# A change to a kernel

A Trainium2 kernel in raw Bass for eight cores. Each change is traced through the code before it is run; then its result is given, and at the end why.

## The inputs

From the reference program:

~~~python
kernel_name = 'mk_xattn_ffn_d1_seqx_r8_83caf0'
~~~

The reference program's inputs, by name, type and shape, before any split over the cores:

~~~text
x: float32 [32, 64, 512]
ctx_4096: float32 [32, 64, 512]
L0_xattn_Wq: float32 [512, 64]
L0_xattn_Wk: float32 [512, 64]
L0_xattn_Wv: float32 [512, 64]
L0_xattn_Wo: float32 [64, 512]
L0_xattn_bo: float32 [64]
L0_xattn_g: float32 [1, 64, 1]
L0_ffn_U_top: float32 [512, 64]
L0_ffn_S_top: float32 [64]
L0_ffn_Vh_top: float32 [64, 512]
L0_ffn_U_tail: float32 [512, 448]
L0_ffn_S_tail: float32 [448]
L0_ffn_Vh_tail: float32 [448, 512]
L0_ffn_U_tail_r: float32 [512, 4]
L0_ffn_S_tail_r: float32 [4]
L0_ffn_Vh_tail_r: float32 [4, 512]
L0_ffn_alpha: float32 [64]
L0_ffn_beta: float32 [64]
L0_ffn_D: float32 [4]
L0_ffn_R: float32 [4, 4]
L0_ffn_bias: float32 [512]
~~~

## The kernel

This version passes the check below. Parts that the changes do not touch are left out, as marked.

~~~python
from contextlib import ExitStack
import numpy as np
import concourse.bass as bass
from concourse import mybir
ALU = mybir.AluOpType
ACT = mybir.ActivationFunctionType
AX = mybir.AxisListType
F32 = mybir.dt.float32
F32R = mybir.dt.float32r
P = 128
CORES = 8
BATCH, C, N = 32 // CORES, 64, 512
HEADS, DH = 8, 64
HID = HEADS * DH
PAIRS = BATCH // 2
TILES = HID // P
CHUNKS = N // P
UNITS = BATCH * CHUNKS
R_TOP, R_INT = 64, 4
R_TILES = N // P
SCALE = float(DH) ** -0.5
LN_EPS = 1e-5
NORM_EPS = 1e-12
BANK = 512
R_GROUPS = (0, 32, 64)
R_ROWS = R_GROUPS[-1] + R_INT
COL_G, COL_BO, COL_S = 0, C, 2 * C
COL_ALPHA, COL_BETA, COLS = COL_S + R_TILES, COL_S + R_TILES + 1, COL_S + R_TILES + 2
R4_V, R4_U, R4_R, R4_S, R4_D = 0, N, 2 * N, 2 * N + R_ROWS, 2 * N + R_ROWS + 1
R4_COLS = R4_D + 1
def ordered(steps):
    names = [step.rstrip("0123456789") for step in steps.split()]
    return [(name, int(step[len(name):])) for name, step in zip(names, steps.split())]
TENSOR_ORDER = ordered("""
    warm_up0 k_logit0 warm_up1 k_turn0 k_logit1 k_turn1 q_logit0 vo_product0 k_turn2 q_shift0 k_logit2 q_shift1
    k_turn3 q_logit1 k_turn4 k_logit3 q_shift2 q_shift3 k_turn5 q_turn0 q_logit2 q_turn1 k_turn6 k_logit4 q_turn2
    k_turn7 q_logit3 q_turn3 m_product0 m_product1 q_turn4 k_turn8 k_logit5 q_logit4 k_turn9 m_product2 m_product3
    k_turn10 q_turn5 k_logit6 k_turn11 q_logit5 q_turn6 g_product0 k_turn12 q_turn7 k_logit7 k_turn13 o_all0 o_all1
    o_all2 o_all3 k_turn14 q_logit6 k_turn15 q_turn8 rank_left0 m_product4 m_product5 m_product6 m_product7 q_turn9
    o_turn0 q_logit7 q_turn10 g_product1 q_turn11 w_product0 w_product1 w_product2 w_product3 w_product4 w_product5
    w_product6 w_product7 w_product8 w_product9 w_product10 w_product11 x1_turn0 q_turn12 o_part1 q_turn13
    w_product12 o_turn1 q_turn14 w_product13 w_product14 w_product15 q_turn15 o_part2 o_part3 o_turn2 x1_turn1
    ffn_all0 o_turn3 ffn_all1 ffn_all2 ffn_all3 ffn_half0 x1_turn2 x1_turn3 ffn_half1 ffn_half2 ffn_half3 ffn_half4
    ffn_half5 ffn_half6 ffn_half7
""")
SCALAR_ORDER = ordered("""
    k_exponent0 k_exponent1 k_copy0 k_copy1 k_exponent2 k_exponent3 k_copy2 q_exponent0 q_exponent1 k_copy3
    k_exponent4 k_exponent5 vo_scale0 vo_scale1 k_copy4 q_exponent2 q_exponent3 k_copy5 q_copy0 k_exponent6
    k_exponent7 q_copy1 k_copy6 v_sum0 q_exponent4 q_copy2 k_copy7 k_exponent8 k_exponent9 q_copy3 v_centre0 v_sum1
    q_exponent5 q_exponent6 k_copy8 q_copy4 u_high0 k_copy9 k_exponent10 k_exponent11 q_exponent7 k_copy10 q_copy5
    m_copy0 u_high1 k_copy11 q_exponent8 k_exponent12 q_copy6 k_exponent13 k_copy12 q_copy7 rank_sum0 k_copy13
    q_exponent9 q_exponent10 k_exponent14 k_exponent15 v_centre1 v_high0 k_copy14 o_copy0 k_copy15 q_exponent11
    rank_right0 v_high1 q_copy8 v_sum2 v_sum3 v_centre2 v_centre3 q_copy9 m_copy1 v_high2 q_copy10 v_high3 u_high2
    u_high3 o_square0 q_exponent12 q_exponent13 w_high0 q_exponent14 q_copy11 q_copy12 w_high2 q_exponent15 o_copy1
    q_copy13 o_square1 x1_high0 q_copy14 q_copy15 w_high3 o_copy2 o_square2 o_copy3 o_square3 x1_high1 x1_high2
    x1_high3
""")
VECTOR_ORDER = ordered("""
    k_maximum0 k_maximum1 x_stats0 x_moments0 x_variance0 x_normal0 k_maximum2 k_maximum3 q_maximum0 q_maximum1
    q_total0 k_maximum4 k_maximum5 q_total1 q_inverse0 x_stats1 q_maximum2 q_maximum3 singular0 q_inverse1
    x_moments1 k_maximum6 k_maximum7 q_total2 q_total3 x_variance1 q_inverse2 q_inverse3 rank_scale0 q_maximum4
    q_maximum5 q_subtract4 q_subtract5 k_maximum8 k_maximum9 q_total4 k_inverse0 singular1 q_inverse4 q_maximum6
    q_maximum7 q_subtract6 q_subtract7 x_normal1 singular2 q_total5 offset0 q_total6 k_maximum10 q_inverse5
    k_maximum11 q_inverse6 q_maximum8 q_maximum9 q_subtract8 q_subtract9 q_total7 q_inverse7 k_maximum12 k_maximum13
    q_maximum10 gain0 q_maximum11 g_normal0 q_total8 q_inverse8 rank_scale1 q_subtract10 k_maximum14 k_maximum15
    q_total9 q_subtract11 rank_basis0 rank_basis1 rank_core0 q_inverse9 rank_core1 q_total10 q_maximum12 q_inverse10
    q_maximum13 rank_split0 q_subtract12 q_subtract13 q_total11 u_low0 rank_rest0 q_inverse11 rank_split1
    q_maximum14 u_low1 u_low2 u_low3 ssq_total0 q_total12 ssq_clamp0 w_low0 q_inverse12 o_gain0 k_inverse1
    q_maximum15 g_normal1 o_scale0 q_subtract14 q_subtract15 q_total13 q_total14 q_inverse13 w_high1 w_low1
    x1_stats0 q_inverse14 q_total15 w_low2 q_inverse15 ssq_total1 x1_bias0 x1_moments0 o_gain1 ssq_clamp1 residual1
    w_low3 x1_variance0 ssq_total2 ssq_clamp2 o_gain2 x1_stats1 ssq_total3 ssq_clamp3 o_gain3 x1_low1 residual2
    residual3 y_sum0 x1_stats2 x1_stats3 x1_low2 x1_low3 x1_moments1 x1_bias1 x1_variance1 x1_bias2 x1_bias3 y_sum1
    y_sum2
""")
POOL_ORDER = ordered("""
    x_rstd0 q_norm0 q_norm1 q_norm2 q_norm3 x_rstd1 q_norm4 q_norm5 q_norm6 q_norm7 g_bias0 q_norm8 v_low0 q_norm9
    q_norm10 v_low1 q_norm11 v_low2 v_low3 norm_pow0 q_norm12 residual0 g_bias1 q_norm13 q_norm14 q_norm15 x1_low0
    norm_pow1 x1_rstd0 norm_pow2 norm_pow3 x1_rstd1
""")
WARM_UPS = 8, 4
SHIFTED = 4
WHOLE_TURNS = 9
TAIL_PARTS = 4
def key_unit(k):
    return 2 * (k // (2 * TILES)) + k % 2, k % (2 * TILES) // 2
def query_unit(v):
    return 2 * (v // (2 * CHUNKS)) + v % 2, v % (2 * CHUNKS) // 2
def rows_of(b):
    return slice(b % 2 * C, (b % 2 + 1) * C)
def half(h):
    return slice(h * N // 2, (h + 1) * N // 2)
FIRST_C, FIRST_WK, FIRST_X, FIRST_WQ = range(4)
WK_PARTS = (slice(0, P), slice(P, HID))
def tail_part(n):
    return (0, 0, range(CHUNKS)) if n == 0 else (1, n - 1, (range(2), range(2, 3), range(3, 4))[n - 1])
def span(js):
    return slice(js[0] * P, (js[-1] + 1) * P)
def xattn_ffn(nc, first, second, vo_w, ctx_t, cols, r4, bias, v_t, u_t, x_t, out):
    es = ExitStack()
    with es:
        def sb(name, shape, dt=F32):
            return es.enter_context(nc.sbuf_tensor(name, shape, dt))
        def sem(name):
            return es.enter_context(nc.semaphore(name))
        def bank(name):
            return es.enter_context(nc.psum_tensor(name, [P, BANK], F32))
        ps_kl = [bank("ps_kl0"), bank("ps_kl1")]
        ps_kt = es.enter_context(nc.psum_tensor("ps_kt", [P, 2, BANK], F32))
        ps_q = [bank("ps_q0"), bank("ps_q1")]
        ps_qt = bank("ps_qt")
        ps_mo = bank("ps_mo")
        ident = sb("ident", [P, P])
        ident_r = sb("ident_r", [P, P], F32R)
        minus_half = sb("minus_half", [P, 2 * CHUNKS])
        scratch = sb("scratch", [P, 1])
        wk_sb = sb("wk_sb", [P, HID])
        wq_sb = sb("wq_sb", [P, HID])
        vo_sb = sb("vo_sb", [P, TILES, 2, C])
        VO = sb("VO", [P, HEADS, 2, C])
        cols_sb = sb("cols_sb", [P, COLS])
        s_tmp = sb("s_tmp", [R_TOP, 2])
        r4_sb = sb("r4_sb", [R_ROWS, R4_COLS])
        r4_tmp = sb("r4_tmp", [R_ROWS, 2])
        R_r = sb("R_r", [R_ROWS, R_ROWS], F32R)
        Bm_r = sb("Bm_r", [R_ROWS, N], F32R)
        rb_r = sb("rb_r", [R_ROWS, N], F32R)
        vr_r = sb("vr_r", [R_ROWS, N], F32R)
        bias_bc = sb("bias_bc", [P, N])
        g_row = sb("g_row", [P, C])
        bo_row = sb("bo_row", [P, C])
        v_sb = sb("v_sb", [P, R_TILES, N])
        u_sb = sb("u_sb", [P, R_TILES, N])
        v_mean = sb("v_mean", [P, R_TILES])
        vr_mean = sb("vr_mean", [R_ROWS, 1])
        V_hi = sb("V_hi", [P, R_TILES, N], F32R)
        V_lo = sb("V_lo", [P, R_TILES, N], F32R)
        U_hi = sb("U_hi", [P, R_TILES, N], F32R)
        U_lo = sb("U_lo", [P, R_TILES, N], F32R)
        c_in = sb("c_in", [P, PAIRS, N])
        x_nrm = sb("x_nrm", [P, PAIRS, N])
        ctxT = sb("ctxT", [P, BATCH, CHUNKS, C])
        x_pair = sb("x_pair", [P, PAIRS, N])
        xT = sb("xT", [P, PAIRS, N])
        st1 = sb("st1", [P, PAIRS, 6])
        mv1 = sb("mv1", [P, PAIRS, 2])
        var1 = sb("var1", [P, PAIRS])
        rstd1 = sb("rstd1", [P, PAIRS])
# ... lines 148 to 168 left out
        x1T_lo = [sb(f"x1T_lo{p}", [P, N], F32R) for p in range(PAIRS)]
        x1b = [sb(f"x1b{p}", [P, N]) for p in range(PAIRS)]
        st2 = sb("st2", [P, PAIRS, CHUNKS, 6])
        mv2 = sb("mv2", [P, PAIRS, 2])
# ... lines 173 to 175 left out
        with ExitStack() as early:
            ekT = [early.enter_context(nc.sbuf_tensor(f"ekT{b}", [P, CHUNKS, HID], F32)) for b in range(BATCH)]
# ... lines 178 to 185 left out
        vo_zero, vo_mm, vo_ok = sem("vo_zero"), sem("vo_mm"), sem("vo_ok")
        s_ok, g_row_ok, bo_row_ok, r4_ok = sem("s_ok"), sem("g_row_ok"), sem("bo_row_ok"), sem("r4_ok")
        rb_mm, rb_ok, vr_ok = sem("rb_mm"), sem("rb_ok"), sem("vr_ok")
        v_hi_ok, u_hi_ok, u_lo_ok = sem("v_hi_ok"), sem("u_hi_ok"), sem("u_lo_ok")
        v_mean_ok, v_cen_ok, vr_mean_ok = sem("v_mean_ok"), sem("v_cen_ok"), sem("vr_mean_ok")
        v_lo_ok = [sem(f"v_lo_ok{r}") for r in range(R_TILES)]
        core_ok, bm_ok, rank_ok, warm_ok = sem("core_ok"), sem("bm_ok"), sem("rank_ok"), sem("warm_ok")
        x_st, x_mv, x_var, x_rs = sem("x_st"), sem("x_mv"), sem("x_var"), sem("x_rs")
# ... lines 194 to 197 left out
        q_logits, q_max, q_shifted, q_exp = sem("q_logits"), sem("q_max"), sem("q_shifted"), sem("q_exp")
        q_sum, q_rec, q_norm, q_tr, q_less = sem("q_sum"), sem("q_rec"), sem("q_norm"), sem("q_tr"), sem("q_less")
        def sems(name):
            return [sem(f"{name}{p}") for p in range(PAIRS)]
# ... lines 202 to 215 left out
        def columns(n):
            return len(tail_part(n)[2]) * P
        def out_at(n):
            return slice(0, columns(n))
        def turned_at(n):
            return slice(0, N) if n == 0 else slice(N // 2, N // 2 + columns(n))
        def wait(eng, s, value):
            if value > 0:
                eng.wait_ge(s, value)
        def halves(p, h):
            return 2 if p == 0 else 2 * p + h + 1
        def channels(ap):
            return ap.rearrange("p (g c) -> p g c", c=C)
        def heads(ap):
            return ap.rearrange("p (h d) -> p h d", h=HEADS)
        block = es.enter_context(nc.Block())
        @block.sync
        def _(sp):
# ... lines 234 to 238 left out
            sp.dma_start(vo_sb[:], vo_w).then_inc(vo_in, 16)
            sp.dma_start(cols_sb[:], cols).then_inc(cols_in, 16)
            sp.dma_start(ctxT[:], ctx_t).then_inc(ctxT_in, 16)
            sp.dma_start(c_in[:, 1, :], second[:, 0, :]).then_inc(c_landed[1], 16)
            sp.dma_start(x_pair[:, 1, :], second[:, 1, :]).then_inc(x_landed[1], 16)
            sp.dma_start(r4_sb[:], r4).then_inc(r4_in, 16)
            sp.dma_start(v_sb[:], v_t).then_inc(v_in, 16)
            sp.dma_start(u_sb[:], u_t).then_inc(u_in, 16)
            sp.dma_start(bias_bc[:], bias.to_broadcast([P, N])).then_inc(bc_in, 16)
            sp.dma_start(xT[:], x_t).then_inc(xT_in, 16)
            sp.wait_ge(y_ok[0], 1)
            sp.dma_start(out[0], y[0][:]).then_inc(y_out, 16)
            for h in range(2):
                sp.wait_ge(y_ok[1], h + 1)
                sp.dma_start(out[1, :, half(h)], y[1][:, half(h)]).then_inc(y_out, 16)
            sp.wait_ge(y_out, 16 * 3)
        @block.gpsimd
        def _(pool):
            last = [(pool_const, 2)]
            def x_rstd(p):
                pool.wait_ge(x_var, p + 1)
                pool.tensor_tensor(rstd1[:, p:p + 1], var1[:, p:p + 1], minus_half[:, 0:1], ALU.pow).then_inc(x_rs, 1)
                last[0] = (x_rs, p + 1)
            def q_norm_(v):
                pool.wait_ge(q_rec, v + 1)
                wait(pool, q_tr, v - 1)
                pool.tensor_tensor(qn[v % 2][:], eq[v % 3][:], rec_q[:, v, :].unsqueeze(2).to_broadcast([P, HEADS, DH]),
                                   ALU.mult).then_inc(q_norm, 1)
                last[0] = (q_norm, v + 1)
            def v_low(r):
                pool.wait_ge(v_hi_ok, r + 1)
                pool.tensor_tensor(V_lo[:, r, :], v_sb[:, r, :], V_hi[:, r, :], ALU.subtract).then_inc(v_lo_ok[r], 1)
                last[0] = (v_lo_ok[r], 1)
            def norm_pow(n):
                p, at, js = tail_part(n)
                pool.wait_ge(ssq_ok[p], at + 1)
                chunks = slice(js[0], js[-1] + 1)
                pool.tensor_tensor(rnorm[:, p, chunks, :], ssq_c[:, p, chunks, :],
                                   minus_half[:, 0:2 * len(js)].rearrange("p (j b) -> p j b", b=2), ALU.pow).then_inc(rn_ok[p], 1)
                last[0] = (rn_ok[p], at + 1)
            def residual(_):
                pool.wait_ge(xT_in, 16)
                pool.wait_ge(os_ok, 1)
                pool.tensor_tensor(x1T[0][:], o_g[0][:], xT[:, 0, :], ALU.add).then_inc(x1_ok[0], 1)
                last[0] = (x1_ok[0], 1)
            def x1_low(_):
                pool.wait_ge(x1_hi_ok[0], 1)
                pool.tensor_tensor(x1T_lo[0][:], x1T[0][:], x1T_hi[0][:], ALU.subtract).then_inc(x1_lo_ok[0], 1)
                last[0] = (x1_lo_ok[0], 1)
            def g_bias(p):
                pool.wait_ge(bo_row_ok, 1)
                pool.wait_ge(gm_ok, p + 1)
                G = G_sb[:, p, :, :, :].rearrange("p t b o -> p (t b) o")
                pool.tensor_tensor(G, G, bo_row[:].unsqueeze(1).to_broadcast([P, 2 * TILES, C]), ALU.add).then_inc(g_sb, 1)
                last[0] = (g_sb, p + 1)
            def x1_rstd(p):
                pool.wait_ge(var_ok[p], 1)
                pool.tensor_tensor(rstd2[:, p:p + 1], var2[:, p:p + 1], minus_half[:, 0:1], ALU.pow).then_inc(rstd_ok[p], 1)
                last[0] = (rstd_ok[p], 1)
            pool.memset(ident[:], 0.0).then_inc(pool_const, 1)
            pool.memset(minus_half[:], -0.5).then_inc(pool_const, 1)
            pool.wait_ge(pool_const, 1)
            pool.affine_select(out=ident[:], in_=ident[:], compare_op=ALU.not_equal, fill=1.0, base=0,
                               pattern=[[-1, P]], channel_multiplier=1).then_inc(ident_ok, 1)
            pool.memset(VO[:], 0.0).then_inc(vo_zero, 1)
            steps = {"x_rstd": x_rstd, "q_norm": q_norm_, "v_low": v_low, "residual": residual, "norm_pow": norm_pow,
                     "g_bias": g_bias, "x1_low": x1_low, "x1_rstd": x1_rstd}
            for step, i in POOL_ORDER:
                steps[step](i)
        @block.tensor
        def _(pe):
            def k_logit(u):
                p, t = u // TILES, u % TILES
                at = slice(t * P, (t + 1) * P)
                wait(pe, k_exp, 2 * u)
                if u < 2:
                    pe.wait_ge(wk_in[u], 16)
                if t == 0:
                    pe.wait_ge(c_landed[p], 16)
                for b in range(2):
                    last = pe.matmul(ps_kl[b][:], wk_sb[rows_of(b), at], c_in[rows_of(b), p, :], start=True, stop=True)
                last.then_inc(k_logits, 2)
            def k_turn(k):
                if k == 0:
                    pe.wait_ge(ident_ok, 1)
                pe.wait_ge(k_exp, k + 1)
                wait(pe, k_sb, k)
                for j in range(CHUNKS):
                    for h in range(2):
                        r = slice(h * C, (h + 1) * C)
                        last = pe.transpose(ps_kt[:, h, j * C:(j + 1) * C], ek[k % 4][r, j * P:(j + 1) * P], ident[r, r])
                last.then_inc(k_tr, 1)
# ... lines 331 to 344 left out
            def g_product(p):
                pe.wait_ge(m_sb, p + 1)
                for t in range(TILES):
                    for h in range(2):
                        at = t * P + h * DH
                        last = pe.matmul(ps_mo[h * DH:(h + 1) * DH, t * P:(t + 1) * P], M_sb[:, at:at + DH],
                                         VO[:, 2 * t + h, :, :], start=True, stop=True)
                last.then_inc(g_mm, 1)
# ... lines 353 to 367 left out
            def q_shift(v):
                if v == 0:
                    pe.wait_ge(ident_ok, 2)
                pe.wait_ge(q_max, v + 1)
                pe.matmul(ps_q[v % 2][:], ident_r[:], neg_max_q[v % 2][:].unsqueeze(2).to_broadcast([P, HEADS, DH]),
                          start=False, stop=True, skip_group_check=True).then_inc(q_shifted, 1)
            def q_turn(v):
                pe.wait_ge(q_norm, v + 1)
                if v == 0:
                    pe.wait_ge(vo_ok, 4)
# ... lines 378 to 388 left out
            def o_product(p, t, bank_at, q_at):
                for b in range(2):
                    last = pe.matmul(bank_at[b * C:(b + 1) * C, :], G_sb[:, p, t, b, :], qT[2 * p + b][:, t, q_at],
                                     start=(t == 0), stop=(t == TILES - 1))
                return last
            def o_all(t):
                if t == 0:
                    wait(pe, q_sb, 2 * CHUNKS)
                    pe.wait_ge(g_sb, 1)
                last = o_product(0, t, o_bank[0], slice(0, N))
                if t == TILES - 1:
                    last.then_inc(o_mm[0], 1)
            def o_part(n):
                _, at, js = tail_part(n)
                wait(pe, q_sb, 2 * CHUNKS + 2 * (js[-1] + 1))
                if n == 1:
                    pe.wait_ge(g_sb, 2)
                elif n == 2:
                    pe.wait_ge(st_ok[0], 1)
                    pe.wait_ge(x1b_ok[0], 1)
                for t in range(TILES):
                    last = o_product(1, t, o_bank[n][:, out_at(n)], span(js))
                last.then_inc(o_mm[1], 1)
            def o_turn(n):
                p, at, js = tail_part(n)
                pe.wait_ge(o_ok[p], at + 1)
                if p == 0:
                    pe.wait_ge(q_sb, WHOLE_TURNS)
                ps = x1_bank[n][:, turned_at(n)]
                for i, j in enumerate(js):
                    last = pe.transpose(ps[:, i * P:(i + 1) * P], o_sb[p][:, j * P:(j + 1) * P], ident[:])
                last.then_inc(o_tr[p], 1)
            def x1_turn(n):
                p, at, js = tail_part(n)
                pe.wait_ge(x1_ok[p], at + 1)
                ps = x1_bank[n][:, out_at(n)]
                for i, j in enumerate(js):
                    last = pe.transpose(ps[:, i * P:(i + 1) * P], x1T[p][:, j * P:(j + 1) * P], ident[:])
                last.then_inc(x1_tr[p], 1)
            def w_product(n):
                i, r = n // R_TILES, n % R_TILES
                ps = w_bank[i % 2]
                if n == 0:
# ... lines 432 to 434 left out
                if i == 0:
                    pe.wait_ge(v_lo_ok[r], 1)
                    pe.wait_ge(u_lo_ok, r + 1)
                if r == 0 and i >= 2:
                    pe.wait_ge(w_lo_ok, i - 1)
                for a, b in ((V_hi, U_hi), (V_lo, U_hi), (V_hi, U_lo)):
                    pe.matmul(ps[:], a[:, r, i * P:(i + 1) * P], b[:, r, :], start=(r == 0 and a is V_hi and b is U_hi),
                              stop=False)
                if r == R_TILES - 1:
                    pe.matmul(ps[:], vr_r[:, i * P:(i + 1) * P], rb_r[:], start=False, stop=True).then_inc(w_mm, 1)
            def ffn_product(p, i, cols, bank_at):
                at = slice(i * P, (i + 1) * P)
                for a, b in ((x1T_hi, W_hi), (x1T_lo, W_hi), (x1T_hi, W_lo)):
                    last = pe.matmul(bank_at, a[p][:, at], b[:, i, cols], start=(i == 0 and a is x1T_hi and b is W_hi),
                                     stop=(i == CHUNKS - 1 and b is W_lo))
                return last
            def ffn_all(i):
                pe.wait_ge(x1_lo_ok[0], 1)
                pe.wait_ge(w_lo_ok, CHUNKS)
                last = ffn_product(0, i, slice(0, N), y_bank[:])
                if i == CHUNKS - 1:
                    last.then_inc(y_mm[0], 1)
            def ffn_half(n):
                i, h = n // 2, n % 2
                for q in range(1, TAIL_PARTS):
                    if tail_part(q)[2][0] == i:
                        pe.wait_ge(x1_lo_ok[1], q)
                pe.wait_ge(w_lo_ok, CHUNKS)
                if i == 0:
                    pe.wait_ge(*((q_exp, UNITS) if SHIFTED >= UNITS else (q_less, UNITS - SHIFTED)))
                last = ffn_product(1, i, half(h), y_half[h][:, half(h)])
                if i == CHUNKS - 1:
                    last.then_inc(y_mm[1], 1)
            def rank_left(_):
                pe.wait_ge(rank_ok, 2)
                pe.wait_ge(k_exp, UNITS - 1)
                pe.matmul(rb_bank[0:R_ROWS, :], R_r[:], Bm_r[:], start=True, stop=True).then_inc(rb_mm, 1)
            def vo_product(_):
                pe.wait_ge(vo_in, 16)
                for side, ps in ((0, ps_mo), (1, ps_qt)):
                    r = slice(side * DH, (side + 1) * DH)
                    for t in range(TILES):
                        for b in range(2):
                            last = pe.matmul(ps[b * C:(b + 1) * C, t * C:(t + 1) * C], vo_sb[r, t, 0, :], vo_sb[r, t, 1, :],
                                             start=True, stop=True)
                    last.then_inc(vo_mm, 1)
            def warm_up(n):
                pe.wait_ge(warm_ok, 1)
                for i in range(WARM_UPS[n]):
                    pe.matmul(ps_kt[:, 0, :], U_hi[:, 0, 0:P], U_hi[:, 0, :], start=True, stop=True)
            steps = {"k_logit": k_logit, "k_turn": k_turn, "m_product": m_product, "g_product": g_product,
                     "q_logit": q_logit, "q_shift": q_shift, "q_turn": q_turn, "o_all": o_all, "o_part": o_part,
                     "o_turn": o_turn, "x1_turn": x1_turn, "w_product": w_product,
                     "ffn_all": ffn_all, "ffn_half": ffn_half, "rank_left": rank_left,
                     "vo_product": vo_product, "warm_up": warm_up}
            for step, i in TENSOR_ORDER:
                steps[step](i)
        @block.scalar
        def _(act):
            def k_exponent(k):
                b, t = key_unit(k)
                act.wait_ge(k_max, k + 1)
                wait(act, k_tr, k - 3)
                act.activation(ek[k % 4][:], ps_kl[k % 2][:], ACT.Exp, bias=neg_max_k[:, k:k + 1],
                               accum_out=sum_k[:, b // 2, t, b % 2:b % 2 + 1]).then_inc(k_exp, 1)
            def k_copy(k):
                b, t = key_unit(k)
                act.wait_ge(k_tr, k + 1)
                act.activation(ekT[b][:, :, t * P:(t + 1) * P].rearrange("p j (h i) -> p j h i", h=2), ps_kt[:, :, 0:BANK // 2].rearrange("p h (j i) -> p j h i", j=CHUNKS),
                               ACT.Copy).then_inc(k_sb, 1)
            def vo_scale(side):
                if side == 0:
                    act.wait_ge(vo_zero, 1)
                act.wait_ge(vo_mm, side + 1)
                ps = (ps_mo, ps_qt)[side]
                for b in range(2):
                    r = slice(b * C, (b + 1) * C)
                    act.activation(VO[:].rearrange("p (t s) a o -> p t s a o", s=2)[r, :, side, b, :],
                                   ps[r, 0:TILES * C].rearrange("p (t o) -> p t o", t=TILES),
                                   ACT.Copy, scale=SCALE).then_inc(vo_ok, 1)
            def m_copy(p):
                act.wait_ge(m_mm, p + 1)
                act.activation(M_sb[:], ps_mo[:], ACT.Copy).then_inc(m_sb, 1)
            def q_exponent(v):
                if v < SHIFTED:
                    act.wait_ge(q_shifted, v + 1)
                    wait(act, q_norm, v - 2)
                    act.activation(eq[v % 3][:], heads(ps_q[v % 2][:]), ACT.Exp).then_inc(q_exp, 1)
                else:
                    act.wait_ge(q_less, v + 1 - SHIFTED)
                    act.activation(eq[v % 3][:], eq[v % 3][:], ACT.Exp).then_inc(q_exp, 1)
            def q_copy(v):
                act.wait_ge(q_tr, v + 1)
                b, j = query_unit(v)
                if v < WHOLE_TURNS:
                    act.activation(qT[b][:, :, j * P:(j + 1) * P], ps_qt[:].rearrange("p (t n) -> p t n", t=TILES),
                                   ACT.Copy).then_inc(q_sb, 1)
                else:
                    act.activation(qT[b][:, :, j * P:(j + 1) * P].rearrange("p t (h i) -> p t h i", h=2),
                                   ps_kt[:, :, 0:BANK // 2].rearrange("p h (t i) -> p t h i", t=TILES),
                                   ACT.Copy).then_inc(q_sb, 1)
            def v_sum(r):
                act.wait_ge(v_in, 16)
                wait(act, v_mean_ok, r)
                act.activation(x1b[0][:], v_sb[:, r, :], ACT.Copy, scale=-1.0 / N,
                               accum_out=v_mean[:, r:r + 1]).then_inc(v_mean_ok, 1)
            def v_centre(r):
                act.wait_ge(v_mean_ok, r + 1)
                act.activation(v_sb[:, r, :], v_sb[:, r, :], ACT.Identity, bias=v_mean[:, r:r + 1]).then_inc(v_cen_ok, 1)
            def v_high(r):
                act.wait_ge(v_cen_ok, r + 1)
                act.activation(V_hi[:, r, :], v_sb[:, r, :], ACT.Copy).then_inc(v_hi_ok, 1)
            def rank_sum(_):
                act.wait_ge(r4_in, 16)
                act.activation(x1b[1][0:R_ROWS, :], r4_sb[:, R4_V:R4_V + N], ACT.Copy, scale=-1.0 / N, accum_out=vr_mean[:]).then_inc(vr_mean_ok, 1)
            def rank_right(_):
                act.wait_ge(vr_mean_ok, 1)
                act.activation(vr_r[:], r4_sb[:, R4_V:R4_V + N], ACT.Identity, bias=vr_mean[:]).then_inc(vr_ok, 1)
            def u_high(r):
                if r == 0:
                    act.wait_ge(s_ok, 3)
                    act.wait_ge(u_in, 16)
                act.activation(U_hi[:, r, :], u_sb[:, r, :], ACT.Identity, scale=cols_sb[:, COL_S + r:COL_S + r + 1]).then_inc(u_hi_ok, 1)
            def o_copy(n):
                p, at, js = tail_part(n)
                act.wait_ge(o_mm[p], at + 1)
                act.activation(o_sb[p][:, span(js)], o_bank[n][:, out_at(n)], ACT.Copy).then_inc(o_ok[p], 1)
            def o_square(n):
                p, at, js = tail_part(n)
                act.wait_ge(o_tr[p], at + 1)
                act.activation(o_sq[p][:, span(js)], x1_bank[n][:, turned_at(n)], ACT.Square).then_inc(sq_ok[p], 1)
            def x1_high(n):
                p, at, js = tail_part(n)
                act.wait_ge(x1_ok[p], at + 1)
                act.activation(x1T_hi[p][:, span(js)], x1T[p][:, span(js)], ACT.Copy).then_inc(x1_hi_ok[p], 1)
            def w_high(i):
                act.wait_ge(w_mm, i + 1)
                act.wait_ge(m_mm, PAIRS)
                act.activation(W_hi[:, i, :], w_bank[i % 2][:], ACT.Copy).then_inc(w_hi_ok[i], 1)
            act.wait_ge(warm_ok, 1)
            act.activation(scratch[:], U_hi[:, 0, 0:1].bitcast(F32), ACT.Exp)
            steps = {"vo_scale": vo_scale, "k_exponent": k_exponent, "k_copy": k_copy, "m_copy": m_copy, "q_exponent": q_exponent,
                     "q_copy": q_copy, "v_sum": v_sum, "v_centre": v_centre, "v_high": v_high, "rank_sum": rank_sum, "rank_right": rank_right, "u_high": u_high, "o_copy": o_copy, "o_square": o_square,
                     "x1_high": x1_high, "w_high": w_high}
            for step, i in SCALAR_ORDER:
                steps[step](i)
        @block.vector
        def _(dve):
            def x_stats(p):
                dve.wait_ge(x_landed[p], 16)
                dve.bn_stats(st1[:, p, :], x_pair[:, p, :]).then_inc(x_st, 1)
            def x_moments(p):
                dve.wait_ge(x_st, p + 1)
                dve.bn_aggr(mv1[:, p, :], st1[:, p, :]).then_inc(x_mv, 1)
            def x_variance(p):
                dve.wait_ge(x_mv, p + 1)
                dve.tensor_scalar(var1[:, p:p + 1], mv1[:, p, 1:2], LN_EPS, None, ALU.add).then_inc(x_var, 1)
            def x_normal(p):
                dve.wait_ge(x_rs, p + 1)
                dve.tensor_scalar(x_nrm[:, p, :], x_pair[:, p, :], mv1[:, p, 0:1], rstd1[:, p:p + 1],
                                  ALU.subtract, ALU.mult).then_inc(x_nrm_ok, 1)
            def k_maximum(k):
                dve.wait_ge(k_logits, k + 1)
                dve.tensor_reduce(neg_max_k[:, k:k + 1], ps_kl[k % 2][:], AX.X, ALU.max, negate=True).then_inc(k_max, 1)
            def q_maximum(v):
                dve.wait_ge(q_logits, v + 1)
                if v < SHIFTED:
                    wait(dve, q_shifted, v - 1)
                    maxima = neg_max_q[v % 2]
                else:
                    maxima = neg_max_f[v % 2]
                dve.tensor_reduce(maxima[:], heads(ps_q[v % 2][:]), AX.X, ALU.max, negate=True).then_inc(q_max, 1)
            def q_subtract(v):
                dve.wait_ge(q_max, v + 1)
                wait(dve, q_norm, v - 2)
                dve.tensor_tensor(eq[v % 3][:], heads(ps_q[v % 2][:]), neg_max_f[v % 2][:].unsqueeze(2).to_broadcast([P, HEADS, DH]),
                                  ALU.add).then_inc(q_less, 1)
            def q_total(v):
                dve.wait_ge(q_exp, v + 1)
                dve.tensor_reduce(sum_q[:, v, :], eq[v % 3][:], AX.X, ALU.add).then_inc(q_sum, 1)
            def q_inverse(v):
                dve.wait_ge(q_sum, v + 1)
                dve.reciprocal(rec_q[:, v, :], sum_q[:, v, :]).then_inc(q_rec, 1)
            def k_inverse(p):
                dve.wait_ge(k_exp, 2 * TILES * (p + 1))
                dve.reciprocal(rec_k[:, p, :, :], sum_k[:, p, :, :]).then_inc(m_rec, 1)
            def g_normal(p):
                dve.wait_ge(m_rec, p + 1)
                dve.wait_ge(g_mm, p + 1)
                dve.tensor_tensor(G_sb[:, p, :, :, :], ps_mo[:].rearrange("p (t b o) -> p t b o", t=TILES, b=2),
                                  rec_k[:, p, :, :].unsqueeze(3).to_broadcast([P, TILES, 2, C]), ALU.mult).then_inc(gm_ok, 1)
            def gain(_):
                dve.wait_ge(cols_in, 16)
                dve.tensor_scalar(g_row[:], cols_sb[:, COL_G:COL_G + C], float(C) ** 0.5, None, ALU.mult).then_inc(g_row_ok, 1)
            def offset(_):
                dve.wait_ge(cols_in, 16)
                dve.tensor_scalar(bo_row[:], cols_sb[:, COL_BO:COL_BO + C], 1.0 / HEADS, None, ALU.mult).then_inc(bo_row_ok, 1)
            def singular(i):
                top = slice(0, R_TOP)
                if i == 0:
                    dve.wait_ge(cols_in, 16)
                    dve.tensor_tensor(s_tmp[:, 0:1], cols_sb[top, COL_S:COL_S + 1], cols_sb[top, COL_ALPHA:COL_ALPHA + 1],
                                      ALU.mult).then_inc(s_ok, 1)
                elif i == 1:
                    dve.wait_ge(s_ok, 1)
                    dve.tensor_tensor(s_tmp[:, 1:2], s_tmp[:, 0:1], cols_sb[top, COL_BETA:COL_BETA + 1],
                                      ALU.add).then_inc(s_ok, 1)
                else:
                    dve.wait_ge(s_ok, 2)
                    dve.tensor_scalar(cols_sb[top, COL_S:COL_S + 1], s_tmp[:, 1:2], 0.0, None, ALU.max).then_inc(s_ok, 1)
            def u_low(r):
                dve.wait_ge(u_hi_ok, r + 1)
                dve.scalar_tensor_tensor(out=U_lo[:, r, :], in0=u_sb[:, r, :], scalar=cols_sb[:, COL_S + r:COL_S + r + 1],
                                         in1=U_hi[:, r, :], op0=ALU.mult, op1=ALU.subtract).then_inc(u_lo_ok, 1)
            def rank_scale(i):
                if i == 0:
                    dve.wait_ge(r4_in, 16)
                    dve.tensor_scalar(r4_tmp[:, 0:1], r4_sb[:, R4_D:R4_D + 1], 0.0, None, ALU.max).then_inc(r4_ok, 1)
                else:
                    dve.wait_ge(r4_ok, 1)
                    dve.tensor_tensor(r4_tmp[:, 1:2], r4_sb[:, R4_S:R4_S + 1], r4_tmp[:, 0:1], ALU.mult).then_inc(r4_ok, 1)
            def rank_core(i):
                low = slice(R_GROUPS[2], R_GROUPS[2] + R_INT)
                if i == 0:
                    dve.wait_ge(r4_in, 16)
                    dve.tensor_copy(R_r[:], r4_sb[:, R4_R:R4_R + R_ROWS]).then_inc(core_ok, 1)
                else:
                    dve.wait_ge(core_ok, 1)
                    dve.tensor_tensor(R_r[low, :], r4_sb[low, R4_R:R4_R + R_ROWS], R_r[low, :], ALU.subtract).then_inc(rank_ok, 1)
            def rank_basis(i):
                low = slice(R_GROUPS[1], R_GROUPS[1] + R_INT)
                if i == 0:
                    dve.wait_ge(r4_ok, 2)
                    dve.tensor_scalar(Bm_r[:], r4_sb[:, R4_U:R4_U + N], r4_tmp[:, 1:2], None, ALU.mult).then_inc(bm_ok, 1)
                else:
                    dve.wait_ge(bm_ok, 1)
                    dve.scalar_tensor_tensor(out=Bm_r[low, :], in0=r4_sb[low, R4_U:R4_U + N], scalar=r4_tmp[low, 1:2],
                                             in1=Bm_r[low, :], op0=ALU.mult, op1=ALU.subtract).then_inc(rank_ok, 1)
            def rank_rest(_):
                low = slice(R_GROUPS[1], R_GROUPS[1] + R_INT)
                dve.wait_ge(vr_ok, 1)
                dve.scalar_tensor_tensor(out=vr_r[low, :], in0=r4_sb[low, R4_V:R4_V + N], scalar=vr_mean[low, :],
                                         in1=vr_r[low, :], op0=ALU.add, op1=ALU.subtract).then_inc(vr_ok, 1)
            def rank_split(i):
                low = slice(R_GROUPS[2], R_GROUPS[2] + R_INT)
                if i == 0:
                    dve.wait_ge(rb_mm, 1)
                    dve.tensor_copy(rb_r[:], rb_bank[0:R_ROWS, :]).then_inc(rb_ok, 1)
                else:
                    dve.wait_ge(rb_ok, 1)
                    dve.tensor_tensor(rb_r[low, :], rb_bank[low, :], rb_r[low, :], ALU.subtract).then_inc(rb_ok, 1)
            def o_gain(n):
                p, at, js = tail_part(n)
                if n == 0:
                    dve.wait_ge(g_row_ok, 1)
                dve.wait_ge(sq_ok[p], at + 1)
                dve.tensor_tensor(channels(o_g[p][:, span(js)]), channels(x1_bank[n][:, turned_at(n)]),
                                  g_row[:].unsqueeze(1).to_broadcast([P, 2 * len(js), C]), ALU.mult).then_inc(og_ok[p], 1)
            def ssq_total(n):
                p, at, js = tail_part(n)
                dve.wait_ge(sq_ok[p], at + 1)
                dve.tensor_reduce(ssq[:, p, js[0]:js[-1] + 1, :].rearrange("p j b -> p (j b)"), channels(o_sq[p][:, span(js)]),
                                  AX.X, ALU.add).then_inc(ssq_sum[p], 1)
            def ssq_clamp(n):
                p, at, js = tail_part(n)
                dve.wait_ge(ssq_sum[p], at + 1)
                dve.tensor_scalar(ssq_c[:, p, js[0]:js[-1] + 1, :], ssq[:, p, js[0]:js[-1] + 1, :],
                                  NORM_EPS ** 2, None, ALU.max).then_inc(ssq_ok[p], 1)
            def o_scale(_):
                dve.wait_ge(og_ok[0], 1)
                dve.wait_ge(rn_ok[0], 1)
                dve.tensor_tensor(channels(o_g[0][:]), channels(o_g[0][:]),
                                  rnorm[:, 0, :, :].rearrange("p j b -> p (j b)").unsqueeze(2).to_broadcast([P, 2 * CHUNKS, C]),
                                  ALU.mult).then_inc(os_ok, 1)
            def residual(n):
                _, at, js = tail_part(n)
                dve.wait_ge(xT_in, 16)
                dve.wait_ge(og_ok[1], at + 1)
                dve.wait_ge(rn_ok[1], at + 1)
                for j in js:
                    for b in range(2):
                        cols = slice(j * P + b * C, j * P + (b + 1) * C)
                        last = dve.scalar_tensor_tensor(out=x1T[1][:, cols], in0=o_g[1][:, cols], scalar=rnorm[:, 1, j, b:b + 1],
                                                        in1=xT[:, 1, cols], op0=ALU.mult, op1=ALU.add)
                last.then_inc(x1_ok[1], 1)
            def x1_stats(n):
                p, at, js = tail_part(n)
                dve.wait_ge(x1_tr[p], at + 1)
                ps = x1_bank[n][:, out_at(n)]
                for i, j in enumerate(js if p else (0,)):
                    dve.bn_stats(st2[:, p, j, :], ps[:, i * P:(i + 1) * P] if p else ps).then_inc(st_ok[p], 1)
            def x1_bias(n):
                p, at, js = tail_part(n)
                dve.wait_ge(bc_in, 16)
                dve.wait_ge(x1_tr[p], at + 1)
                dve.tensor_tensor(x1b[p][:, span(js)], x1_bank[n][:, out_at(n)], bias_bc[:, span(js)], ALU.add).then_inc(x1b_ok[p], 1)
            def x1_moments(p):
                parts = 1 if p == 0 else CHUNKS
                dve.wait_ge(st_ok[p], parts)
                dve.bn_aggr(mv2[:, p, :], st2[:, p, 0:parts, :]).then_inc(mv_ok[p], 1)
            def x1_variance(p):
                dve.wait_ge(mv_ok[p], 1)
                dve.tensor_scalar(var2[:, p:p + 1], mv2[:, p, 1:2], LN_EPS, None, ALU.add).then_inc(var_ok[p], 1)
            def x1_low(n):
                p, at, js = tail_part(n)
                dve.wait_ge(x1_hi_ok[p], at + 1)
                dve.tensor_tensor(x1T_lo[p][:, span(js)], x1T[p][:, span(js)], x1T_hi[p][:, span(js)],
                                  ALU.subtract).then_inc(x1_lo_ok[p], 1)
            def w_high(i):
                dve.wait_ge(w_mm, i + 1)
                dve.wait_ge(m_mm, PAIRS)
                dve.tensor_copy(W_hi[:, i, :], w_bank[i % 2][:]).then_inc(w_hi_ok[i], 1)
            def w_low(i):
                dve.wait_ge(w_hi_ok[i], 1)
                dve.tensor_tensor(W_lo[:, i, :], w_bank[i % 2][:], W_hi[:, i, :], ALU.subtract).then_inc(w_lo_ok, 1)
            def y_sum(n):
                p, cols = (0, slice(0, N)) if n == 0 else (1, half(n - 1))
                dve.wait_ge(x1b_ok[p], 1 if p == 0 else TAIL_PARTS - 1)
                dve.wait_ge(rstd_ok[p], 1)
                dve.wait_ge(y_mm[p], max(n, 1))
                ps = y_bank if p == 0 else y_half[n - 1]
                dve.scalar_tensor_tensor(out=y[p][:, cols], in0=ps[:, cols], scalar=rstd2[:, p:p + 1],
                                         in1=x1b[p][:, cols], op0=ALU.mult, op1=ALU.add).then_inc(y_ok[p], 1)
            dve.memset(U_hi[:, 0, :].bitcast(F32), 0.0).then_inc(warm_ok, 1)
            dve.wait_ge(ident_ok, 1)
            dve.tensor_copy(ident_r[:], ident[:]).then_inc(ident_ok, 1)
            steps = {"x_stats": x_stats, "x_moments": x_moments,
                     "x_variance": x_variance, "x_normal": x_normal,
                     "k_maximum": k_maximum, "q_maximum": q_maximum, "q_subtract": q_subtract,
                     "q_total": q_total, "q_inverse": q_inverse, "k_inverse": k_inverse,
                     "g_normal": g_normal, "gain": gain, "singular": singular, "u_low": u_low, "rank_scale": rank_scale,
                     "rank_core": rank_core, "rank_basis": rank_basis, "rank_split": rank_split, "rank_rest": rank_rest, "ssq_clamp": ssq_clamp,
                     "o_gain": o_gain, "ssq_total": ssq_total, "o_scale": o_scale, "residual": residual, "x1_bias": x1_bias, "offset": offset, "x1_stats": x1_stats, "x1_moments": x1_moments,
                     "x1_variance": x1_variance, "x1_low": x1_low, "w_high": w_high, "w_low": w_low, "y_sum": y_sum}
            for step, i in VECTOR_ORDER:
                steps[step](i)
def build():
    nc = bass.Bass("TRN2", target_bir_lowering=False)
    def arg(name, shape):
        return nc.dram_tensor(name, shape, F32, kind="ExternalInput").ap()
    out = nc.dram_tensor("out", [PAIRS, P, N], F32, kind="ExternalOutput").ap()
    xattn_ffn(nc, arg("first", [P, 4, N]), arg("second", [P, 2, N]), arg("vo_w", [P, TILES, 2, C]),
              arg("ctx_t", [P, BATCH, CHUNKS, C]), arg("cols", [P, COLS]), arg("r4", [R_ROWS, R4_COLS]),
              arg("bias", [1, N]), arg("v_t", [P, R_TILES, N]), arg("u_t", [P, R_TILES, N]),
              arg("x_t", [P, PAIRS, N]), out)
    return nc
def kernel(x, ctx_4096, L0_xattn_Wq, L0_xattn_Wk, L0_xattn_Wv, L0_xattn_Wo, L0_xattn_bo, L0_xattn_g, L0_ffn_U_top,
           L0_ffn_S_top, L0_ffn_Vh_top, L0_ffn_U_tail, L0_ffn_S_tail, L0_ffn_Vh_tail, L0_ffn_U_tail_r,
           L0_ffn_S_tail_r, L0_ffn_Vh_tail_r, L0_ffn_alpha, L0_ffn_beta, L0_ffn_D, L0_ffn_R, L0_ffn_bias):
    from concourse.bass_utils import run_bass_kernel_spmd
    f32 = np.float32
    x, ctx = np.asarray(x), np.asarray(ctx_4096)
    def twice(a):
        return np.concatenate([a, a], axis=-2)
    def rows_first(a):
        return np.ascontiguousarray(np.asarray(a).reshape(-1, P, a.shape[-1]).transpose(1, 0, 2))
# ... lines 791 to 796 left out
    cols[:, COL_BO:COL_BO + C] = np.asarray(L0_xattn_bo)
    cols[:, COL_S:COL_S + R_TILES] = np.concatenate([np.asarray(L0_ffn_S_top), np.asarray(L0_ffn_S_tail)]).reshape(R_TILES, P).T
    cols[0:R_TOP, COL_ALPHA] = np.asarray(L0_ffn_alpha)
    cols[0:R_TOP, COL_BETA] = np.asarray(L0_ffn_beta)
    r4 = np.zeros((R_ROWS, R4_COLS), f32)
    for at in R_GROUPS:
# ... lines 803 to 808 left out
        r4[rows, R4_D] = np.asarray(L0_ffn_D)
    shared = {"vo_w": vo_w, "cols": cols, "r4": r4, "bias": np.asarray(L0_ffn_bias).reshape(1, N), "v_t": v_t, "u_t": u_t}
    maps = []
    for c in range(CORES):
# ... lines 813 to 823 left out
~~~

## The check

Each version is built for the chip and then run in the instruction-level simulator with its race detector on. The run must end, and the outputs must be finite and agree with the reference within bounds. A version can fail by a data race, a semaphore race, a deadlock, NaN or inf, wrong values, a read of memory that it has not written, or a refusal by the build. The simulator fills memory that was never written with NaN and refuses most reads of bytes that still belong to an earlier tile.

## Change 1, to the kernel above

~~~diff
--- before.py
+++ after.py
@@ -56,26 +56,10 @@
     x1_high3
 """)
 VECTOR_ORDER = ordered("""
-    k_maximum0 k_maximum1 x_stats0 x_moments0 x_variance0 x_normal0 k_maximum2 k_maximum3 q_maximum0 q_maximum1
-    q_total0 k_maximum4 k_maximum5 q_total1 q_inverse0 x_stats1 q_maximum2 q_maximum3 singular0 q_inverse1
-    x_moments1 k_maximum6 k_maximum7 q_total2 q_total3 x_variance1 q_inverse2 q_inverse3 rank_scale0 q_maximum4
-    q_maximum5 q_subtract4 q_subtract5 k_maximum8 k_maximum9 q_total4 k_inverse0 singular1 q_inverse4 q_maximum6
-    q_maximum7 q_subtract6 q_subtract7 x_normal1 singular2 q_total5 offset0 q_total6 k_maximum10 q_inverse5
-    k_maximum11 q_inverse6 q_maximum8 q_maximum9 q_subtract8 q_subtract9 q_total7 q_inverse7 k_maximum12 k_maximum13
-    q_maximum10 gain0 q_maximum11 g_normal0 q_total8 q_inverse8 rank_scale1 q_subtract10 k_maximum14 k_maximum15
-    q_total9 q_subtract11 rank_basis0 rank_basis1 rank_core0 q_inverse9 rank_core1 q_total10 q_maximum12 q_inverse10
-    q_maximum13 rank_split0 q_subtract12 q_subtract13 q_total11 u_low0 rank_rest0 q_inverse11 rank_split1
-    q_maximum14 u_low1 u_low2 u_low3 ssq_total0 q_total12 ssq_clamp0 w_low0 q_inverse12 o_gain0 k_inverse1
-    q_maximum15 g_normal1 o_scale0 q_subtract14 q_subtract15 q_total13 q_total14 q_inverse13 w_high1 w_low1
-    x1_stats0 q_inverse14 q_total15 w_low2 q_inverse15 ssq_total1 x1_bias0 x1_moments0 o_gain1 ssq_clamp1 residual1
-    w_low3 x1_variance0 ssq_total2 ssq_clamp2 o_gain2 x1_stats1 ssq_total3 ssq_clamp3 o_gain3 x1_low1 residual2
-    residual3 y_sum0 x1_stats2 x1_stats3 x1_low2 x1_low3 x1_moments1 x1_bias1 x1_variance1 x1_bias2 x1_bias3 y_sum1
-    y_sum2
+    k_maximum0 k_maximum1 x_stats0 x_moments0 x_variance0 x_normal0 k_maximum2 k_maximum3 q_maximum0 q_maximum1 q_total0 k_maximum4 k_maximum5 q_total1 q_inverse0 x_stats1 q_maximum2 q_maximum3 singular0 q_inverse1 x_moments1 k_maximum6 k_maximum7 q_total2 q_total3 x_variance1 q_inverse2 q_inverse3 rank_scale0 q_maximum4 q_maximum5 q_subtract4 q_subtract5 k_maximum8 k_maximum9 q_total4 k_inverse0 singular1 q_inverse4 q_maximum6 q_maximum7 q_subtract6 q_subtract7 x_normal1 singular2 singular3 q_total5 offset0 q_total6 k_maximum10 q_inverse5 k_maximum11 q_inverse6 q_maximum8 q_maximum9 q_subtract8 q_subtract9 q_total7 q_inverse7 k_maximum12 k_maximum13 q_maximum10 gain0 q_maximum11 g_normal0 q_total8 q_inverse8 rank_scale1 q_subtract10 k_maximum14 k_maximum15 q_total9 q_subtract11 rank_basis0 rank_basis1 rank_core0 q_inverse9 rank_core1 q_total10 q_maximum12 q_inverse10 q_maximum13 rank_split0 q_subtract12 q_subtract13 q_total11 rank_rest0 q_inverse11 rank_split1 q_maximum14 ssq_total0 q_total12 ssq_clamp0 w_low0 q_inverse12 o_gain0 k_inverse1 q_maximum15 g_normal1 o_scale0 q_subtract14 q_subtract15 q_total13 q_total14 q_inverse13 w_high1 w_low1 x1_stats0 q_inverse14 q_total15 w_low2 q_inverse15 ssq_total1 x1_bias0 x1_moments0 o_gain1 ssq_clamp1 residual1 w_low3 x1_variance0 ssq_total2 ssq_clamp2 o_gain2 x1_stats1 ssq_total3 ssq_clamp3 o_gain3 x1_low1 residual2 residual3 y_sum0 x1_stats2 x1_stats3 x1_low2 x1_low3 x1_moments1 x1_bias1 x1_variance1 x1_bias2 x1_bias3 y_sum1 y_sum2
 """)
 POOL_ORDER = ordered("""
-    x_rstd0 q_norm0 q_norm1 q_norm2 q_norm3 x_rstd1 q_norm4 q_norm5 q_norm6 q_norm7 g_bias0 q_norm8 v_low0 q_norm9
-    q_norm10 v_low1 q_norm11 v_low2 v_low3 norm_pow0 q_norm12 residual0 g_bias1 q_norm13 q_norm14 q_norm15 x1_low0
-    norm_pow1 x1_rstd0 norm_pow2 norm_pow3 x1_rstd1
+    x_rstd0 q_norm0 q_norm1 q_norm2 q_norm3 x_rstd1 q_norm4 q_norm5 q_norm6 q_norm7 g_bias0 q_norm8 v_low0 q_norm9 q_norm10 v_low1 q_norm11 v_low2 v_low3 u_low0 u_low1 u_low2 u_low3 norm_pow0 q_norm12 residual0 g_bias1 q_norm13 q_norm14 q_norm15 x1_low0 norm_pow1 x1_rstd0 norm_pow2 norm_pow3 x1_rstd1
 """)
 WARM_UPS = 8, 4
 SHIFTED = 4
@@ -119,6 +103,7 @@
         VO = sb("VO", [P, HEADS, 2, C])
         cols_sb = sb("cols_sb", [P, COLS])
         s_tmp = sb("s_tmp", [R_TOP, 2])
+        s_mean = sb("s_mean", [P, R_TILES])
         r4_sb = sb("r4_sb", [R_ROWS, R4_COLS])
         r4_tmp = sb("r4_tmp", [R_ROWS, 2])
         R_r = sb("R_r", [R_ROWS, R_ROWS], F32R)
@@ -269,6 +254,10 @@
                 pool.wait_ge(v_hi_ok, r + 1)
                 pool.tensor_tensor(V_lo[:, r, :], v_sb[:, r, :], V_hi[:, r, :], ALU.subtract).then_inc(v_lo_ok[r], 1)
                 last[0] = (v_lo_ok[r], 1)
+            def u_low(r):
+                pool.wait_ge(u_hi_ok, r + 1)
+                pool.tensor_tensor(U_lo[:, r, :], u_sb[:, r, :], U_hi[:, r, :], ALU.subtract).then_inc(u_lo_ok, 1)
+                last[0] = (u_lo_ok, r + 1)
             def norm_pow(n):
                 p, at, js = tail_part(n)
                 pool.wait_ge(ssq_ok[p], at + 1)
@@ -301,7 +290,7 @@
             pool.affine_select(out=ident[:], in_=ident[:], compare_op=ALU.not_equal, fill=1.0, base=0,
                                pattern=[[-1, P]], channel_multiplier=1).then_inc(ident_ok, 1)
             pool.memset(VO[:], 0.0).then_inc(vo_zero, 1)
-            steps = {"x_rstd": x_rstd, "q_norm": q_norm_, "v_low": v_low, "residual": residual, "norm_pow": norm_pow,
+            steps = {"x_rstd": x_rstd, "q_norm": q_norm_, "v_low": v_low, "u_low": u_low, "residual": residual, "norm_pow": norm_pow,
                      "g_bias": g_bias, "x1_low": x1_low, "x1_rstd": x1_rstd}
             for step, i in POOL_ORDER:
                 steps[step](i)
@@ -534,13 +523,16 @@
                                    ps_kt[:, :, 0:BANK // 2].rearrange("p h (t i) -> p t h i", t=TILES),
                                    ACT.Copy).then_inc(q_sb, 1)
             def v_sum(r):
+                if r == 0:
+                    act.wait_ge(s_ok, 4)
                 act.wait_ge(v_in, 16)
                 wait(act, v_mean_ok, r)
-                act.activation(x1b[0][:], v_sb[:, r, :], ACT.Copy, scale=-1.0 / N,
+                act.activation(x1b[0][:], v_sb[:, r, :], ACT.Identity, scale=s_mean[:, r:r + 1],
                                accum_out=v_mean[:, r:r + 1]).then_inc(v_mean_ok, 1)
             def v_centre(r):
                 act.wait_ge(v_mean_ok, r + 1)
-                act.activation(v_sb[:, r, :], v_sb[:, r, :], ACT.Identity, bias=v_mean[:, r:r + 1]).then_inc(v_cen_ok, 1)
+                act.activation(v_sb[:, r, :], v_sb[:, r, :], ACT.Identity, bias=v_mean[:, r:r + 1],
+                               scale=cols_sb[:, COL_S + r:COL_S + r + 1]).then_inc(v_cen_ok, 1)
             def v_high(r):
                 act.wait_ge(v_cen_ok, r + 1)
                 act.activation(V_hi[:, r, :], v_sb[:, r, :], ACT.Copy).then_inc(v_hi_ok, 1)
@@ -552,9 +544,8 @@
                 act.activation(vr_r[:], r4_sb[:, R4_V:R4_V + N], ACT.Identity, bias=vr_mean[:]).then_inc(vr_ok, 1)
             def u_high(r):
                 if r == 0:
-                    act.wait_ge(s_ok, 3)
                     act.wait_ge(u_in, 16)
-                act.activation(U_hi[:, r, :], u_sb[:, r, :], ACT.Identity, scale=cols_sb[:, COL_S + r:COL_S + r + 1]).then_inc(u_hi_ok, 1)
+                act.activation(U_hi[:, r, :], u_sb[:, r, :], ACT.Copy).then_inc(u_hi_ok, 1)
             def o_copy(n):
                 p, at, js = tail_part(n)
                 act.wait_ge(o_mm[p], at + 1)
@@ -639,13 +630,12 @@
                     dve.wait_ge(s_ok, 1)
                     dve.tensor_tensor(s_tmp[:, 1:2], s_tmp[:, 0:1], cols_sb[top, COL_BETA:COL_BETA + 1],
                                       ALU.add).then_inc(s_ok, 1)
+                elif i == 3:
+                    dve.wait_ge(s_ok, 3)
+                    dve.tensor_scalar(s_mean[:], cols_sb[:, COL_S:COL_S + R_TILES], -1.0 / N, None, ALU.mult).then_inc(s_ok, 1)
                 else:
                     dve.wait_ge(s_ok, 2)
                     dve.tensor_scalar(cols_sb[top, COL_S:COL_S + 1], s_tmp[:, 1:2], 0.0, None, ALU.max).then_inc(s_ok, 1)
-            def u_low(r):
-                dve.wait_ge(u_hi_ok, r + 1)
-                dve.scalar_tensor_tensor(out=U_lo[:, r, :], in0=u_sb[:, r, :], scalar=cols_sb[:, COL_S + r:COL_S + r + 1],
-                                         in1=U_hi[:, r, :], op0=ALU.mult, op1=ALU.subtract).then_inc(u_lo_ok, 1)
             def rank_scale(i):
                 if i == 0:
                     dve.wait_ge(r4_in, 16)
@@ -762,7 +752,7 @@
                      "x_variance": x_variance, "x_normal": x_normal,
                      "k_maximum": k_maximum, "q_maximum": q_maximum, "q_subtract": q_subtract,
                      "q_total": q_total, "q_inverse": q_inverse, "k_inverse": k_inverse,
-                     "g_normal": g_normal, "gain": gain, "singular": singular, "u_low": u_low, "rank_scale": rank_scale,
+                     "g_normal": g_normal, "gain": gain, "singular": singular, "rank_scale": rank_scale,
                      "rank_core": rank_core, "rank_basis": rank_basis, "rank_split": rank_split, "rank_rest": rank_rest, "ssq_clamp": ssq_clamp,
                      "o_gain": o_gain, "ssq_total": ssq_total, "o_scale": o_scale, "residual": residual, "x1_bias": x1_bias, "offset": offset, "x1_stats": x1_stats, "x1_moments": x1_moments,
                      "x1_variance": x1_variance, "x1_low": x1_low, "w_high": w_high, "w_low": w_low, "y_sum": y_sum}
~~~

### Trace

1. Hunks in order.
   - `VECTOR_ORDER`: `singular3` enters after `singular2`; `u_low0` to `u_low3` leave.
   - `POOL_ORDER`: `u_low0` to `u_low3` enter after `v_low3`.
   - SBUF: new `s_mean`, `[P, R_TILES]`, 16 bytes a partition.
   - GpSimd gains `u_low`, which reads `u_sb` and `U_hi`, writes `U_lo`, and increments `u_lo_ok`; its `steps` table gains the name.
   - `v_sum` gains `act.wait_ge(s_ok, 4)` at r = 0 and takes a per-partition scale from `s_mean`, with `ACT.Identity`.
   - `v_centre` gains a scale from `cols_sb`.
   - `u_high` loses `act.wait_ge(s_ok, 3)` and its scale.
   - `singular` gains branch `i == 3`, the fourth increment of `s_ok`.
   - The VectorE `u_low` and its table entry go.

2. Arithmetic. Before, U carried the factor S and V was centred: V − mean(V). Now `s_mean` = −S/N, so `accum_out` of `v_sum` gives −S·mean(V). `v_centre` then computes S·V − S·mean(V). U is a plain copy with remainder `u_sb - U_hi`. The product V·S·U sums over the same partition index, and S sits on the same partition and column r of `cols_sb` in both forms. The `vr_r` correction is untouched. The value is the same apart from rounding.

3. `s_mean` writer and readers. `singular3` waits `dve.wait_ge(s_ok, 3)`, so `singular2` has rewritten rows 0 to 63 of column 0. The other entries came by the DMA that `singular0` awaited through `cols_in`. All 128 rows and 4 columns of `s_mean` are written. The first reader, `v_sum0`, waits for 4. Later readers follow on the same engine, and `v_centre` reads `cols_sb` behind that wait as well. Are the increments ordered? Branches 1, 2 and 3 wait for 1, 2 and 3, so `s_ok` climbs one known step at a time. Data order closes.

4. GpSimd `u_low`. The operands are SBUF only, so the Trainium skill's rule that GpSimd cannot touch PSUM is not met. The shape and dtypes match `V_lo[:, r, :], v_sb[:, r, :], V_hi[:, r, :]`. `pool.wait_ge(u_hi_ok, r + 1)` orders `U_hi`, and also `u_sb`, since `u_high0` waited `u_in` at 16 before it ran. The readers in `w_product` wait `pe.wait_ge(u_lo_ok, r + 1)`. The four increments come from one engine in sequence with no other incrementer. `u_low0` to `u_low3` touch distinct r. No fault here.

5. The removed wait in `u_high`. `U_hi` no longer reads `cols_sb`, so no data needs it. The warm-up matmuls read `U_hi[:, 0, :]`; does `u_high0` still follow them? `u_high0` sits in `SCALAR_ORDER` after `k_copy8`, which waits `k_tr` of 9. `k_turn8` is queued on TensorE after both `warm_up` steps, and the skill has MATMULs complete in program order. Closed.

6. The new wait in `v_sum0`: can it be met? ScalarE queue around it: `... q_exponent2 q_exponent3 k_copy5 q_copy0 k_exponent6 k_exponent7 q_copy1 k_copy6 v_sum0 q_exponent4 q_copy2 ...`. At this point ScalarE has issued `q_exponent0` to `q_exponent3` and no more, so `q_exp` can reach only 4. `v_sum0` stops the queue until `s_ok` is 4.

   VectorE queue: `... singular0 q_inverse1 ... rank_scale0 q_maximum4 q_maximum5 q_subtract4 q_subtract5 k_maximum8 k_maximum9 q_total4 k_inverse0 singular1 q_inverse4 ... x_normal1 singular2 singular3`. The increments by place: `singular0` gives 1 early; `singular1`, `singular2` and `singular3` all lie behind `q_total4`.

   `q_total4` opens with `dve.wait_ge(q_exp, v + 1)`, here `q_exp` at 5. The fifth increment of `q_exp` is by `q_exponent4` in `act.activation(eq[v % 3][:], eq[v % 3][:], ACT.Exp).then_inc(q_exp, 1)`. That step stands on ScalarE directly after `v_sum0`.

   So ScalarE at `v_sum0` waits for `s_ok` 4 while the value is 1. VectorE at `q_total4` waits for `q_exp` 5 while the value is 4. Each waits for an instruction queued behind the other's wait.

7. Could something else break the cycle? `q_exp` is incremented in the printed lines only inside `q_exponent`, on ScalarE. `s_ok` is incremented only inside `singular`, on VectorE. Each engine works its own stream in order, and a `wait_ge` stops that stream; the skill calls the ScalarE and VectorE queues strict FIFO. No schedule lets `q_exponent4` pass `v_sum0`, or `singular1` pass `q_total4`.

   In the old code, the `s_ok` wait stood in `u_high0`. That step comes after `q_exponent5`, `q_exponent6` and `q_copy4`, so `q_exp` had reached 7. The last step before `singular2` that waits on `q_exp` is `q_total4`, needing 5, so that wait closed. The move carried it forward past `q_exponent4`, while the `singular` steps stayed in place.

8. Does the run reach this point? The earlier VectorE waits, up to `k_maximum9`, need `k_logit4`, which needs `k_exp` 8. `k_exponent7` is queued before `v_sum0`, so that is available. `q_subtract5` waits `q_norm` 3 and lies behind steps whose inputs are already issued. Even if some such step stalled, `singular1` would be no nearer. Parts of `q_logit` and `q_turn` are left out; they cannot add an increment on ScalarE ahead of `v_sum0`.

9. Remaining places, briefly. The GpSimd `u_low3` before `norm_pow0` needs `u_high3`, which on ScalarE precedes `o_square0` and `q_exponent12`; GpSimd's earlier `q_norm11` needs `q_exponent11`, which is earlier too. No second cycle shows there. The `[P, 1]` scale from SBUF is legal for ACTIVATE, and the skill allows an accumulator output with it. Space grows by 16 bytes a partition plus any padding, which is small.

10. Weighing. The operands, orders and arithmetic hold, and no race was found on the path to the stall. The circular wait of step 6 is certain on every schedule: `v_sum0` needs `singular3`, behind `q_total4`, which needs `q_exponent4`, behind `v_sum0`. Forecast: the run should stop in a deadlock, with ScalarE held on `s_ok` and VectorE on `q_exp`, and the other engines then starved.

Verdict before the run: it deadlocks (chance of passing: 2 in 100).

### Result

The version deadlocked.

~~~text
DeadlockException: Deadlock detected!
simulate(): machine quiescent with 5 timeline(s) still parked — deadlock:
  Core 0: DVE waits for ACT, ACT waits for DVE.
  Core 0: DVE is stuck at I-1083 (EventSemaphore, just before kernel.py:605): q_exp (Sem159) is 4 and must be >= 5. ACT I-840 (Activation, kernel.py:514) would add 1, but comes 4 instructions after I-836, where ACT is stuck; 11 more instructions would add to it.
  Core 0: ACT is stuck at I-836 (EventSemaphore, just before kernel.py:530): s_ok (Sem119) is 1 and must be >= 4. DVE I-1088 (TensorTensor, kernel.py:631) would add 1, but comes 5 instructions after I-1083, where DVE is stuck; 2 more instructions would add to it.
  Core 0: SP is stuck at I-61 (EventSemaphore, just before kernel.py:235): y_ok0 (Sem202) is 0 and must be >= 1. DVE I-1304 (TensorScalarPtr, kernel.py:746) would add 1, but comes 221 instructions after I-1083, where DVE is stuck.
  Core 0: PL is stuck at I-91 (EventSemaphore, just before kernel.py:250): q_rec (Sem161) is 4 and must be >= 5. DVE I-1090 (Reciprocal, kernel.py:608) would add 1, but comes 7 instructions after I-1083, where DVE is stuck; 11 more instructions would add to it.
  Core 0: PE is stuck at I-338 (EventSemaphore, just before kernel.py:372): q_sb (Sem150) is 2 and must be >= 3. ACT I-842 (Activation, kernel.py:519) would add 1, but comes 6 instructions after I-836, where ACT is stuck; 13 more instructions would add to it.
~~~

## Trying a fix

Step 6 found it: ACT I-836 is `v_sum0`, held at `s_ok` 1 of 4; DVE I-1083 is `q_total4`, held at `q_exp` 4 of 5. A repair must let `q_exponent4` precede the `s_ok` wait; swapping two neighbours in `SCALAR_ORDER` suffices.

~~~diff
--- before.py
+++ after.py
@@ -47,5 +47,5 @@
     k_exponent0 k_exponent1 k_copy0 k_copy1 k_exponent2 k_exponent3 k_copy2 q_exponent0 q_exponent1 k_copy3
     k_exponent4 k_exponent5 vo_scale0 vo_scale1 k_copy4 q_exponent2 q_exponent3 k_copy5 q_copy0 k_exponent6
-    k_exponent7 q_copy1 k_copy6 v_sum0 q_exponent4 q_copy2 k_copy7 k_exponent8 k_exponent9 q_copy3 v_centre0 v_sum1
+    k_exponent7 q_copy1 k_copy6 q_exponent4 v_sum0 q_copy2 k_copy7 k_exponent8 k_exponent9 q_copy3 v_centre0 v_sum1
     q_exponent5 q_exponent6 k_copy8 q_copy4 u_high0 k_copy9 k_exponent10 k_exponent11 q_exponent7 k_copy10 q_copy5
     m_copy0 u_high1 k_copy11 q_exponent8 k_exponent12 q_copy6 k_exponent13 k_copy12 q_copy7 rank_sum0 k_copy13
~~~

With `q_exponent4` issued, `q_total4` gets `q_exp` 5. `q_subtract7` then needs `q_norm` 5, which needs `q_tr` 3; `q_turn2` supplies that without `q_copy2`. `singular3` follows before `q_total5`, so `s_ok` reaches 4. The risks are a left-out wait in `q_logit` or `q_turn`, and a later fault around GpSimd `u_low`. The printed orders show no second cycle, and the swap adds no increment or storage. Chance of passing: 92 in 100.

The patched version passed the check.

The pass confirms that the swap cures the cycle with every wait kept; the patched version was not run on a chip. ScalarE now holds `q_copy2` and later steps until `singular3`, so that overlap is given up. The cause's "A repair must let `q_exponent4` precede the `s_ok` wait" is too strong: `singular1` to `singular3` ahead of `q_total4` would also break the cycle. That `q_turn2` needs no `q_copy2` rests partly on left-out lines.

## Why change 1 failed

The rule comes from the code: each engine issues its list in order, and `wait_ge` holds the rest of that list. A wait can therefore be met only if no increment that it needs depends on a step behind it. In the passing kernel the `s_ok` wait stood in `u_high0`, behind `q_exponent4`, `q_exponent5` and `q_exponent6`.

A chip would hang too (not run): the Trainium skill's page on debugging hangs names an unsatisfiable set of semaphore waits as a cause.

The trace in hindsight. The forecast of a deadlock was right, and steps 6 and 7 decided it. Step 8 touches the left-out parts of `q_logit` and `q_turn`, but the cycle does not need them. The result settles step 8's doubt whether both engines reach these waits. The patched version's pass supports steps 2 to 5 and 9 in the simulator: the arithmetic, `s_mean`, the GpSimd `u_low` and the dropped wait in `u_high` all stand there unchanged, though no run tested one of them alone.

To carry over. When a semaphore wait is added to a hand-ordered engine list or moves to an earlier step of it, find each increment it needs, and check that neither the increment nor a wait ahead of it on its engine's list depends on a step behind the new wait.
